# A change to a kernel

A Trainium2 kernel in Tile. Each change is traced through the code before it is run; then its result is given, and at the end why.

## The inputs

From the reference program:

~~~python
kernel_name = 'mk_macaron_d1_jaxref_r8_867f2d'
_drawn_inputs = setup_inputs
def setup_inputs(seed: int=0):
    np.random.seed(seed)
    _w = jnp.asarray
    def _L0_attn_setup():
        import jax, jax.numpy as jnp
        import numpy as np
        B, L, D = (2, 256, 128)
        H, HD = (16, 64)
        LD = 32
        key = jax.random.key(seed)
        ks = jax.random.split(key, 6)
        s = lambda fan_in: 1.0 / np.sqrt(fan_in)
        x_bld = jax.random.normal(ks[0], (B, L, D), dtype=jnp.float32)
        Wq = jax.random.normal(ks[1], (D, H, HD), dtype=jnp.float32) * s(D)
        Wkv_down = jax.random.normal(ks[2], (D, LD), dtype=jnp.float32) * s(D)
        Wk_up = jax.random.normal(ks[3], (LD, H, HD), dtype=jnp.float32) * s(LD)
        Wv_up = jax.random.normal(ks[4], (LD, H, HD), dtype=jnp.float32) * s(LD)
        Wout = jax.random.normal(ks[5], (H, HD, D), dtype=jnp.float32) * s(H * HD)
        return {'x_bld': x_bld, 'Wq': Wq, 'Wkv_down': Wkv_down, 'Wk_up': Wk_up, 'Wv_up': Wv_up, 'Wout': Wout}
    _L0_attn_in = _L0_attn_setup()
    def _L0_ffn_setup():
        import jax, jax.numpy as jnp
        import numpy as np
        INT4_QMAX = 7.0
        def simulate_quantize_int4(w):
            scale = jnp.max(jnp.abs(w)) / INT4_QMAX
            q = jnp.clip(jnp.round(w / scale), -8.0, 7.0)
            return q * scale
        key = jax.random.key(seed)
        k_x, k_w, k_bias, k_a, k_b = jax.random.split(key, 5)
        d_in, features, rank = (128, 128, 16)
        x = jax.random.normal(k_x, (4, 1024, d_in), dtype=jnp.float32)
        kernel = jax.random.normal(k_w, (d_in, features), dtype=jnp.float32)
        bias = jax.random.normal(k_bias, (features,), dtype=jnp.float32)
        a = jax.random.normal(k_a, (d_in, rank), dtype=jnp.float32) * (1.0 / np.sqrt(d_in))
        b = jax.random.normal(k_b, (rank, features), dtype=jnp.float32) * 0.01
        return {'x': x, 'kernel': kernel, 'bias': bias, 'a': a, 'b': b}
    _L0_ffn_in = _L0_ffn_setup()
    _d = {'L0_attn_x_bld': _L0_attn_in['x_bld'], 'L0_attn_Wq': _L0_attn_in['Wq'], 'L0_attn_Wkv_down': _L0_attn_in['Wkv_down'], 'L0_attn_Wk_up': _L0_attn_in['Wk_up'], 'L0_attn_Wv_up': _L0_attn_in['Wv_up'], 'L0_attn_Wout': _L0_attn_in['Wout'], 'L0_ffn_kernel': _L0_ffn_in['kernel'], 'L0_ffn_bias': _L0_ffn_in['bias'], 'L0_ffn_a': _L0_ffn_in['a'], 'L0_ffn_b': _L0_ffn_in['b']}
    _x0 = _d['L0_attn_x_bld']
    _d['L0_attn_x_bld'] = jax.random.normal(jax.random.fold_in(jax.random.key(seed), 1), (16, 512, 128), dtype=_x0.dtype)
    del _x0
    return _d
def setup_inputs(seed=0):
    import zlib
    import numpy as np
    out = dict(_drawn_inputs(seed))
    spreads = {}
    factors = {'L0_ffn_a': 8.0, 'L0_ffn_b': 8.0}
    for name, (base, spread) in spreads.items():
        noise = np.random.default_rng([zlib.crc32(name.encode()), seed]).standard_normal(out[name].shape)
        drawn = base * np.exp(spread * noise) if base else spread * noise
        out[name] = jnp.asarray(drawn.astype(out[name].dtype))
    for name, factor in factors.items():
        out[name] = (out[name] * factor).astype(out[name].dtype)
    return out
~~~

## The kernel

This version passes the check below.

~~~python
from contextlib import ExitStack
import concourse.bass as bass
import concourse.tile as tile
from concourse import bass_isa, mybir
from concourse.bass import ts
from concourse.masks import make_causal_mask, make_identity
from concourse._compat import with_exitstack
F32 = mybir.dt.float32
BF16 = mybir.dt.bfloat16
AF = mybir.ActivationFunctionType
ALU = mybir.AluOpType
AX = mybir.AxisListType
PSUM = bass.MemoryType.PSUM
P = 128
EPS = 1e-5
MASK = -1e30
ROUND = 12582912.0
@with_exitstack
def macaron_kernel(
    ctx: ExitStack,
    tc: tile.TileContext,
    x: bass.AP,
    wq_t: bass.AP,
    wkv: bass.AP,
    wk_t: bass.AP,
    wv_t: bass.AP,
    wout: bass.AP,
    ffn_w: bass.AP,
    ffn_bias: bass.AP,
    ffn_a_t: bass.AP,
    ffn_b: bass.AP,
    out: bass.AP,
):
    nc = tc.nc
    B, L, D = x.shape
    LD = wkv.shape[1]
    R = ffn_b.shape[0]
    HD = 64
    H = wq_t.shape[0] // HD
    NT = L // P
    NW = H * HD // P
    HG = P // LD
    NG = H // HG
    assert D == P and NT * P == L and L <= 512 and HG == 4 and H % HG == 0
    scale = HD**-0.5
    assert scale == 0.125
    const = ctx.enter_context(tc.tile_pool(name="const", bufs=1))
    small = ctx.enter_context(tc.tile_pool(name="small", bufs=6))
    io = ctx.enter_context(tc.tile_pool(name="io", bufs=3))
    act2 = ctx.enter_context(tc.tile_pool(name="act2", bufs=2))
    probs = ctx.enter_context(tc.tile_pool(name="probs", bufs=5))
    dram = ctx.enter_context(tc.tile_pool(name="dram", bufs=4, space=bass.MemoryType.DRAM))
    ps_x = ctx.enter_context(tc.tile_pool(name="ps_x", bufs=1, space=PSUM))
    ps_o = ctx.enter_context(tc.tile_pool(name="ps_o", bufs=1, space=PSUM))
    ps_m = ctx.enter_context(tc.tile_pool(name="ps_m", bufs=3, space=PSUM))
    nc.scalar.preload_act_table_set("natural_log_exp_and_others")
    def load_x(b):
        x_sb = io.tile([P, NT, D], F32, tag="x", name=f"x_{b}")
        nc.sync.dma_start(x_sb, x[b].rearrange("(t p) d -> p t d", p=P))
        return x_sb
    xs = {0: load_x(0)}
    w_sb = const.tile([P, D], F32, tag="w_sb", name="w_sb")
    nc.scalar.dma_start(w_sb, ffn_w)
    a_sb = const.tile([R, D], F32, tag="a_sb", name="a_sb")
    nc.scalar.dma_start(a_sb, ffn_a_t)
    b_sb = const.tile([R, D], F32, tag="b_sb", name="b_sb")
    nc.scalar.dma_start(b_sb, ffn_b)
    bias_sb = const.tile([P, D], F32, tag="bias_sb", name="bias_sb")
    nc.scalar.dma_start(bias_sb, ffn_bias.partition_broadcast(P))
    wkv_sb = const.tile([P, LD], F32, tag="wkv_sb", name="wkv_sb")
    nc.scalar.dma_start(wkv_sb, wkv)
    def load_heads(src, n, name):
        t = const.tile([P, NW, n], F32, tag=name, name=name)
        nc.sync.dma_start(t, src.rearrange("(t p) n -> p t n", p=P))
        return t
    wq_sb = load_heads(wq_t, D, "wq_sb")
    wk_sb = load_heads(wk_t, LD, "wk_sb")
    wv_sb = load_heads(wv_t, LD, "wv_sb")
    wo_sb = load_heads(wout, D, "wo_sb")
    ident = const.tile([P, P], F32, tag="ident", name="ident")
    make_identity(nc, ident)
    ident_b = const.tile([P, P], BF16, tag="ident_b", name="ident_b")
    nc.vector.tensor_copy(ident_b, ident)
    mask_w = const.tile([P, NT, P], BF16, tag="mask_w", name="mask_w")
    nc.gpsimd.memset(mask_w, 0.0)
    for h in range(HG):
        rows = slice(h * LD, (h + 1) * LD)
        nc.gpsimd.affine_select(
            mask_w[rows, :, :], mask_w[rows, :, :], pattern=[[-LD, NT], [1, P]],
            compare_op=ALU.is_ge, fill=MASK, base=0, channel_multiplier=-1,
        )
    eye_b = const.tile([P, LD], BF16, tag="eye_b", name="eye_b")
    for h in range(HG):
        rows = slice(h * LD, (h + 1) * LD)
        nc.vector.tensor_copy(eye_b[rows, :], ident[rows, ts(h, LD)])
    eye2_b = const.tile([P, 2, LD], BF16, tag="eye2_b", name="eye2_b")
    for k in range(2):
        nc.vector.tensor_copy(eye2_b[:, k, :], eye_b)
    ones_b = const.tile([P, P], BF16, tag="ones_b", name="ones_b")
    nc.vector.memset(ones_b, 1.0)
    ones_f = const.tile([P, LD], F32, tag="ones_f", name="ones_f")
    nc.vector.memset(ones_f, 1.0)
    terms = []
    for k in range(2):
        t3 = const.tile([P, NT, P], BF16, tag=f"terms{k}", name=f"terms{k}")
        nc.vector.memset(t3, 0.0)
        terms.append(t3)
    seven = const.tile([P, 1], F32, tag="seven", name="seven")
    nc.vector.memset(seven, 7.0)
    def split(v, n, name):
        c = const.tile([P, n], F32, tag=f"{name}_c", name=f"{name}_c")
        hi = const.tile([P, n], F32, tag=f"{name}_hi", name=f"{name}_hi")
        lo = const.tile([P, n], F32, tag=f"{name}_lo", name=f"{name}_lo")
        nc.vector.tensor_scalar(c, v, 4097.0, None, ALU.mult)
        nc.vector.tensor_tensor(hi, c, v, ALU.subtract)
        nc.vector.tensor_tensor(hi, c, hi, ALU.subtract)
        nc.vector.tensor_tensor(lo, v, hi, ALU.subtract)
        return hi, lo
    def divide(num, den, n, name):
        rden = const.tile([P, 1], F32, tag=f"{name}_r", name=f"{name}_r")
        nc.vector.reciprocal(rden, den)
        nden = const.tile([P, 1], F32, tag=f"{name}_n", name=f"{name}_n")
        nc.vector.tensor_scalar(nden, den, -1.0, None, ALU.mult)
        q = const.tile([P, n], F32, tag=f"{name}_q", name=f"{name}_q")
        nc.vector.tensor_scalar(q, num, rden, None, ALU.mult)
        q_hi, q_lo = split(q, n, f"{name}_sq")
        d_hi, d_lo = split(nden, 1, f"{name}_sd")
        rest = const.tile([P, n], F32, tag=f"{name}_e", name=f"{name}_e")
        nc.vector.scalar_tensor_tensor(rest, q_hi, d_hi, num, ALU.mult, ALU.add)
        nc.vector.scalar_tensor_tensor(rest, q_hi, d_lo, rest, ALU.mult, ALU.add)
        nc.vector.scalar_tensor_tensor(rest, q_lo, d_hi, rest, ALU.mult, ALU.add)
        nc.vector.scalar_tensor_tensor(rest, q_lo, d_lo, rest, ALU.mult, ALU.add)
        nc.vector.scalar_tensor_tensor(q, rest, rden, q, ALU.mult, ALU.add)
        return q
    wmax = const.tile([P, 1], F32, tag="wmax", name="wmax")
    nc.vector.tensor_reduce(wmax, w_sb, AX.X, ALU.max, apply_absolute_value=True)
    wmax_all = const.tile([P, 1], F32, tag="wmax_all", name="wmax_all")
    nc.gpsimd.partition_all_reduce(wmax_all, wmax, P, bass_isa.ReduceOp.max)
    qscale = divide(wmax_all, seven, 1, "qs")
    quant = divide(w_sb, qscale, D, "qw")
    nc.vector.tensor_scalar(quant, quant, ROUND, -ROUND, ALU.add, ALU.add)
    nc.vector.tensor_scalar(quant, quant, 7.0, -8.0, ALU.min, ALU.max)
    ab = ps_m.tile([P, 512], F32, tag="m", name="ab")
    nc.tensor.matmul(ab[:, :D], lhsT=a_sb, rhs=b_sb, start=True, stop=True)
    w_eff = const.tile([P, D], F32, tag="w_eff", name="w_eff")
    nc.vector.tensor_scalar(quant, quant, qscale, None, ALU.mult)
    nc.vector.tensor_tensor(w_eff, ab[:, :D], quant, ALU.add)
    nc.vector.tensor_scalar(w_eff, w_eff, 0.5, None, ALU.mult)
    nc.vector.tensor_scalar(bias_sb, bias_sb, 0.5, None, ALU.mult)
    wqk = const.tile([P, NW, 2, LD], F32, tag="wqk", name="wqk")
    acc = ps_x.tile([P, 2, 512], F32, tag="sx", name="wqk_ps")
    for t in range(NW):
        for r in range(2):
            rows = slice(r * HD, (r + 1) * HD)
            nc.tensor.matmul(
                acc[:, r, ts(t, LD)], lhsT=wq_sb[rows, t, :], rhs=wk_sb[rows, t, :],
                start=True, stop=True,
            )
    for r in range(2):
        nc.vector.tensor_scalar(
            wqk[:, :, r, :],
            acc[:, r, : NW * LD].rearrange("p (t c) -> p t c", c=LD),
            scale, None, ALU.mult,
        )
    wqk_flat = wqk.rearrange("p t r c -> p (t r c)")
    wvo = const.tile([P, NG, D], F32, tag="wvo", name="wvo")
    acc = ps_x.tile([P, 2, 512], F32, tag="tx", name="wvo_ps")
    for g in range(NG):
        for j in range(HG):
            t, r = divmod(g * HG + j, 2)
            rows = slice(r * HD, (r + 1) * HD)
            nc.tensor.matmul(
                acc[ts(j, LD), r, ts(g, D)], lhsT=wv_sb[rows, t, :], rhs=wo_sb[rows, t, :],
                start=True, stop=True,
            )
    for j in range(HG):
        nc.vector.tensor_copy(
            wvo[ts(j, LD), :, :],
            acc[ts(j, LD), j % 2, : NG * D].rearrange("p (g d) -> p g d", d=D),
        )
    wkv4 = const.tile([P, HG, LD], F32, tag="wkv4", name="wkv4")
    for j in range(HG):
        nc.vector.tensor_copy(wkv4[:, j, :], wkv_sb)
    wkv4_flat = wkv4.rearrange("p j c -> p (j c)")
    bias_bc = bias_sb.unsqueeze(1).to_broadcast([P, NT, D])
    def ln_stats(src, name, st, blocks):
        if "stats" not in st:
            st["stats"] = small.tile([P, NT, nc.vector.BN_STATS_DIM], F32, tag="stats", name=f"st_{name}")
            st["mv"] = small.tile([P, NT, 2], F32, tag="mv", name=f"mv_{name}")
        for t in blocks:
            nc.vector.bn_stats(st["stats"][:, t, :], src[:, t, :])
        for t in blocks:
            nc.vector.bn_aggr(st["mv"][:, t, :], st["stats"][:, t, :])
        if blocks[-1] == NT - 1:
            st["v"] = small.tile([P, NT], F32, tag="v", name=f"v_{name}")
            nc.gpsimd.tensor_scalar(st["v"], st["mv"][:, :, 1], EPS, 1.0, ALU.add, ALU.mult)
    def ln_rstd(name, st):
        v = st["v"]
        y = st["y"] = small.tile([P, NT], F32, tag="y", name=f"y_{name}")
        nc.scalar.activation(y, v, AF.Ln)
        nc.scalar.activation(y, y, AF.Exp, scale=-0.5)
        e = small.tile([P, NT], F32, tag="e", name=f"e_{name}")
        nc.gpsimd.tensor_tensor(e, y, y, ALU.mult)
        nc.gpsimd.tensor_tensor(e, e, v, ALU.mult)
        nc.gpsimd.tensor_scalar(e, e, -0.5, 1.5, ALU.mult, ALU.add)
        nc.gpsimd.tensor_tensor(y, y, e, ALU.mult)
    def ln_apply(src, name, st):
        xn = st["xn"] = act2.tile([P, NT, D], F32, tag="xn", name=f"xn_{name}")
        for t in range(NT):
            nc.vector.tensor_scalar(
                xn[:, t, :], src[:, t, :], st["mv"][:, t, 0:1], st["y"][:, t : t + 1],
                ALU.subtract, ALU.mult,
            )
    def ln_turn(name, st, tag):
        tp = ps_m.tile([P, 512], F32, tag="m", name=f"tp_{name}")
        for t in range(NT):
            nc.tensor.transpose(tp[:, ts(t, P)], st["xn"][:, t, :], ident)
        xnt = st["t"] = act2.tile([P, L], F32, tag=tag, name=f"{tag}_{name}")
        nc.scalar.copy(xnt, tp[:, :L])
    def ffn(xnt, src, name, tag, bufs):
        xb = act2.tile([P, NT, D], F32, tag="xb", name=f"xb_{name}")
        nc.gpsimd.tensor_tensor(xb, src, bias_bc, ALU.add)
        fp = ps_m.tile([P, NT, D], F32, tag="m", name=f"fp_{name}")
        for t in range(NT):
            nc.tensor.matmul(fp[:, t, :], lhsT=xnt[:, ts(t, P)], rhs=w_eff, start=True, stop=True)
        dst = io.tile([P, NT, D], F32, tag=tag, name=f"{tag}_{name}", bufs=bufs)
        nc.vector.tensor_tensor(dst, fp, xb, ALU.add)
        return dst
    def front(b, st):
        x_sb = xs.pop(b)
        if b + 1 < B:
            xs[b + 1] = load_x(b + 1)
        na, nb = f"a{b}", f"b{b}"
        a, c = {}, {}
        ln_stats(x_sb, na, a, (0, 1))
        yield
        ln_stats(x_sb, na, a, (2, 3))
        yield
        ln_rstd(na, a)
        yield
        ln_apply(x_sb, na, a)
        yield
        ln_turn(na, a, "xnt")
        yield
        yield
        x1 = st["x1"] = ffn(a["t"], x_sb, na, "x1", 6)
        yield
        ln_stats(x1, nb, c, (0, 1))
        yield
        ln_stats(x1, nb, c, (2, 3))
        yield
        ln_rstd(nb, c)
        yield
        ln_apply(x1, nb, c)
        yield
        yield
        ln_turn(nb, c, "xnt_b")
        xnt = c["t"]
        yield
        yield
        mp = ps_m.tile([P, 512], F32, tag="m", name=f"kt_ps_{b}")
        nc.tensor.matmul(mp[:, :L], lhsT=wkv4_flat, rhs=xnt, start=True, stop=True)
        kt = st["kt"] = act2.tile([P, L], F32, tag="kt", name=f"kt_{b}", bufs=3)
        nc.vector.tensor_copy(kt, mp[:, :L])
        yield
        yield
        mp = ps_m.tile([P, NT, LD], F32, tag="m", name=f"lat_ps_{b}")
        for t in range(NT):
            nc.tensor.matmul(mp[:, t, :], lhsT=xnt[:, ts(t, P)], rhs=wkv_sb, start=True, stop=True)
        lat = st["lat"] = act2.tile([P, NT, LD], F32, tag="lat", name=f"lat_{b}", bufs=3)
        nc.vector.tensor_copy(lat, mp)
        yield
        yield
        qt = st["qt"] = act2.tile([P, NG, L], F32, tag="qt", name=f"qt_{b}", bufs=3)
        for g in range(NG):
            mp = ps_m.tile([P, 512], F32, tag="m", name=f"qt_ps_{b}_{g}")
            nc.tensor.matmul(mp[:, :L], lhsT=wqk_flat[:, ts(g, P)], rhs=xnt, start=True, stop=True)
            nc.scalar.copy(qt[:, g, :], mp[:, :L])
            yield
            yield
    def tail(b, st):
        yp = ps_m.tile([P, NT, D], F32, tag="m", name=f"yp_{b}")
        for t in range(NT):
            for g in range(NG):
                nc.tensor.matmul(
                    yp[:, t, :], lhsT=st["ot"][:, g, ts(t, P)], rhs=wvo[:, g, :],
                    start=(g == 0), stop=(g == NG - 1),
                )
            if t < NT - 1:
                yield
                yield
                if t == 0:
                    yield
                    yield
        x2 = io.tile([P, NT, D], F32, tag="x2", name=f"x2_{b}")
        nc.vector.tensor_tensor(x2, yp, st["x1"], ALU.add)
        yield
        c, nm = {}, f"c{b}"
        ln_stats(x2, nm, c, (0, 1))
        yield
        ln_stats(x2, nm, c, (2, 3))
        yield
        ln_rstd(nm, c)
        yield
        ln_apply(x2, nm, c)
        yield
        yield
        yield
        yield
        ln_turn(nm, c, "xnt_c")
        yield
        yield
        yield
        yield
        x3 = ffn(c["t"], x2, nm, "x3", 3)
        nc.sync.dma_start(out[b].rearrange("(t p) d -> p t d", p=P), x3)
        yield
    S_CHUNKS = (((1, 0), (0, 256)), ((3, 0),), ((2, 0),))
    T_CHUNKS = (((0, 0, 256, 0), (1, 128, 128, 256)), ((0, 256, 256, 0), (1, 256, 256, 256)),
                ((2, 256, 256, 0), (3, 384, 128, 256)))
    T_COLS = (384, 512, 384)
    def s_parts(sc, st, g, c, pair):
        small_, large = [], []
        for s in range(NT):
            for k in range(2):
                h = 2 * pair + k
                rows = ts(h, LD)
                if c == 0:
                    dst = sc[:, k, 128:384].rearrange("p (u n) -> p u n", u=2)[:, :, ts(s, LD)]
                    eye = eye2_b[rows, :, :]
                else:
                    d = S_CHUNKS[c][0][0] * P
                    dst = sc[:, k, d + s * LD : d + (s + 1) * LD]
                    eye = eye_b[rows, :]
                small_.append((dst, mask_w[rows, s, :], eye, s == 0, False))
        for i, col in S_CHUNKS[c]:
            for k0 in range(0, (i + 1) * P, 256):
                n = min(256, (i + 1) * P - k0)
                for k in range(2):
                    rows = ts(2 * pair + k, LD)
                    large.append((sc[:, k, col + k0 : col + k0 + n], st["qt"][rows, g, ts(i, P)],
                                  st["kt"][rows, k0 : k0 + n], False, True))
        return small_, large
    def t_parts(sc, st, g, c, pair):
        small_, large = [], []
        for n_, (j, q0, n, col) in enumerate(T_CHUNKS[c]):
            for k in range(2):
                h = 2 * pair + k
                small_.append((sc[:, k, col : col + n], ones_b[h * LD : h * LD + 3, :],
                               st["rows", g][h * LD : h * LD + 3, q0 : q0 + n], n_ == 0, False))
            for k in range(2):
                rows = ts(2 * pair + k, LD)
                large.append((sc[:, k, col : col + n], st["kt"][rows, ts(j, P)],
                              st["qt"][rows, g, q0 : q0 + n], False, True))
        return small_, large
    def burst(s_unit, t_unit):
        lists = []
        if t_unit:
            st, g, c, pair = t_unit
            tx = ps_x.tile([P, 2, 512], F32, tag="tx", name=f"tx_{st['b']}_{g}_{c}_{pair}")
            lists.append(t_parts(tx, *t_unit))
        if s_unit:
            st, g, c, pair = s_unit
            sx = ps_x.tile([P, 2, 512], F32, tag="sx", name=f"sx_{st['b']}_{g}_{c}_{pair}")
            lists.append(s_parts(sx, *s_unit))
        for kind in range(2):
            seqs = [x[kind] for x in lists]
            for i in range(0, max(map(len, seqs), default=0), 2):
                for seq in seqs:
                    for dst, w, mv, first, last in seq[i : i + 2]:
                        nc.tensor.matmul(dst, lhsT=w, rhs=mv, start=first, stop=last, skip_group_check=True)
        if s_unit:
            st, g, c, pair = s_unit
            if ("nmax", g) not in st:
                st["nmax", g] = small.tile([P, NT, HG], F32, tag="nmax", name=f"nmax_{st['b']}_{g}")
            for i, col in S_CHUNKS[c]:
                nc.vector.tensor_reduce(
                    st["nmax", g][:, i, ts(pair, 2)], sx[:, :, col : col + (i + 1) * P], AX.X, ALU.max,
                    negate=True,
                )
        if t_unit:
            st, g, c, pair = t_unit
            if pair == 0:
                st["pt", g, c] = probs.tile([P, HG, 512], F32, tag="pt", name=f"pt_{st['b']}_{g}_{c}")
            pt = st["pt", g, c][:, ts(pair, 2), :]
            n = T_COLS[c]
            nc.scalar.activation(pt[:, :, :n], tx[:, :, :n], AF.Exp)
            if c != 1:
                diag = pt.rearrange("p h (u n) -> p h u n", u=2)[:, :, :, :P]
                nc.gpsimd.affine_select(
                    diag, diag, pattern=[[0, 2], [0, 2], [1, P]], compare_op=ALU.is_ge, fill=0.0,
                    base=0, channel_multiplier=-1,
                )
    def maxima(st, g, k):
        t3 = terms[k].rearrange("p i (h c) -> p i h c", c=LD)
        left = st["nmax", g]
        for r in range(3):
            nc.gpsimd.tensor_copy(t3[:, :, :, r], left)
            if r < 2:
                rest = small.tile([P, NT, HG], F32, tag=f"rest{r}", name=f"rest{r}_{st['b']}_{g}")
                nc.gpsimd.tensor_tensor(rest, left, t3[:, :, :, r], ALU.subtract)
                left = rest
    def maxima_t(st, g, k):
        tp = ps_m.tile([P, NT, P], BF16, tag="m", name=f"mt_{st['b']}_{g}")
        for i in range(NT):
            nc.tensor.transpose(tp[:, i, :], terms[k][:, i, :], ident_b)
        rows = st["rows", g] = act2.tile([P, NT * P], BF16, tag="rows", name=f"rows_{st['b']}_{g}", bufs=3)
        nc.scalar.copy(rows, tp.rearrange("p i q -> p (i q)"))
    def values(st, g, c):
        half = 0 if c == 0 else 1
        if c < 2:
            st["o_ps"] = ps_o.tile([P, 512], F32, tag="o", name=f"o_{st['b']}_{g}_{half}")
        o_ps, pt = st["o_ps"], st["pt", g, c]
        for n_, (j, q0, n, col) in enumerate(T_CHUNKS[c]):
            q = q0 - 256 * half
            for what in range(2):
                w = ones_f if what else st["lat"][:, j, :]
                for h in range(HG):
                    nc.tensor.matmul(
                        o_ps[ts(h, LD), 256 * what + q : 256 * what + q + n], lhsT=w,
                        rhs=pt[:, h, col : col + n], start=(c < 2 and n_ == 0 and not what),
                        stop=(c != 1 and n_ == 1), skip_group_check=True,
                    )
        if c == 1:
            return
        if half == 0:
            st["osb", g] = act2.tile([P, 2, 512], F32, tag="osb", name=f"osb_{st['b']}_{g}", bufs=4)
        nc.scalar.copy(st["osb", g][:, half, :], o_ps)
        if half:
            sums = dram.tile([HG, 2, 256], F32, tag="sums", name=f"sums_{st['b']}_{g}")
            for h in range(HG):
                nc.sync.dma_start(sums[h : h + 1], st["osb", g][h * LD : h * LD + 1, :, 256:])
            st["sums", g] = small.tile([P, HG * L // P], F32, tag="sum", name=f"sum_{st['b']}_{g}")
            nc.sync.dma_start(st["sums", g], sums.rearrange("h u n -> (h u n)").rearrange("(p n) -> p n", p=P))
    def reciprocals(st, g):
        rec = small.tile([P, HG * L // P], F32, tag="rec", name=f"rec_{st['b']}_{g}")
        nc.vector.reciprocal(rec, st["sums", g])
        recs = dram.tile([HG, L], F32, tag="recs", name=f"recs_{st['b']}_{g}")
        nc.sync.dma_start(recs.rearrange("h n -> (h n)").rearrange("(p n) -> p n", p=P), rec)
        rb = st["rb", g] = act2.tile([P, L], F32, tag="rb", name=f"rb_{st['b']}_{g}", bufs=3)
        for h in range(HG):
            nc.sync.dma_start(rb[ts(h, LD), :], recs[h : h + 1, :].partition_broadcast(LD))
    def normalise(st, g):
        if g == 0:
            st["ot"] = act2.tile([P, NG, L], F32, tag="ot", name=f"ot_{st['b']}")
        nc.gpsimd.tensor_tensor(
            st["ot"][:, g, :].rearrange("p (u n) -> p u n", u=2), st["osb", g][:, :, :256],
            st["rb", g].rearrange("p (u n) -> p u n", u=2), ALU.mult,
        )
    ctx.enter_context(tc.manual_schedule())
    states = [{"b": b} for b in range(B)]
    groups = [(states[b], g) for b in range(B) for g in range(NG)]
    N = len(groups)
    STEPS = 6
    LAG = 2
    for _ in front(0, states[0]):
        pass
    def at(n):
        return groups[n] if 0 <= n < N else None
    fronts, tails = [], []
    def advance(gens):
        for x in list(gens):
            if next(x, "done") == "done":
                gens.remove(x)
    WINDOW = NG * STEPS
    for step in range((N + LAG + 2) * STEPS):
        slot, r = divmod(step, STEPS)
        s_at, t_at = at(slot), at(slot - LAG)
        c = r // 2
        pair = r % 2
        burst((*s_at, c, 1 - pair) if s_at else None, (*t_at, c, pair) if t_at else None)
        w, phase = divmod(step, WINDOW)
        if phase == WINDOW - 4 and w + 2 < B or step == 0 and B > 1:
            b = w + 2 if step else 1
            fronts.append(front(b, states[b]))
        if phase == 0 and 0 <= w - 2 < B:
            tails.append(tail(w - 2, states[w - 2]))
        m_at = at(slot - 1)
        if m_at and r == 0:
            maxima(*m_at, slot % 2)
        if m_at and r == 2:
            maxima_t(*m_at, slot % 2)
        if r == 1 and at(slot - LAG - 1):
            values(*at(slot - LAG - 1), 2)
        if r == 0 and at(slot - LAG - 2):
            reciprocals(*at(slot - LAG - 2))
        if r == 4 and at(slot - LAG - 2):
            normalise(*at(slot - LAG - 2))
        if t_at and r in (3, 5):
            values(*t_at, r // 2 - 1)
        advance(fronts)
        advance(tails)
    for x in tails:
        for _ in x:
            pass
    for b in range(w - 1, B):
        for _ in tail(b, states[b]):
            pass
def kernel(
    L0_attn_x_bld, L0_attn_Wq, L0_attn_Wkv_down, L0_attn_Wk_up, L0_attn_Wv_up, L0_attn_Wout,
    L0_ffn_kernel, L0_ffn_bias, L0_ffn_a, L0_ffn_b,
):
    import numpy as np
    import concourse.bacc as bacc
    from concourse.bass_utils import run_bass_kernel_spmd
    def heads_first(w):
        w = np.asarray(w)
        return w.reshape(w.shape[0], -1).T
    wout = np.asarray(L0_attn_Wout)
    bias = np.asarray(L0_ffn_bias)
    ins = {
        "x": L0_attn_x_bld,
        "wq_t": heads_first(L0_attn_Wq),
        "wkv": L0_attn_Wkv_down,
        "wk_t": heads_first(L0_attn_Wk_up),
        "wv_t": heads_first(L0_attn_Wv_up),
        "wout": wout.reshape(-1, wout.shape[2]),
        "ffn_w": L0_ffn_kernel,
        "ffn_bias": bias.reshape(1, -1),
        "ffn_a_t": np.asarray(L0_ffn_a).T,
        "ffn_b": L0_ffn_b,
    }
    nc = bacc.Bacc("TRN2", target_bir_lowering=False, num_devices=1)
    arrays, args = {}, []
    for name, a in ins.items():
        a = np.ascontiguousarray(a)
        arrays[f"in_{name}_dram"] = a
        args.append(
            nc.dram_tensor(f"in_{name}_dram", a.shape, mybir.dt.from_np(a.dtype), kind="ExternalInput").ap()
        )
    shape = arrays["in_x_dram"].shape
    args.append(nc.dram_tensor("out_0_dram", shape, F32, kind="ExternalOutput").ap())
    with tile.TileContext(nc) as tc:
        macaron_kernel(tc, *args)
    r = run_bass_kernel_spmd(nc, [arrays], core_ids=[0])
    return r.results[0]["out_0_dram"]
~~~

## The check

Each version is built for the chip and then run in the instruction-level simulator with its race detector on. The run must end, and the outputs must be finite and agree with the reference within bounds. A version can fail by a data race, a semaphore race, a deadlock, NaN or inf, wrong values, a read of memory that it has not written, or a refusal by the build. The simulator fills memory that was never written with NaN and refuses most reads of bytes that still belong to an earlier tile. Tile gives a tile its slot at its first write; tiles of one tag take their slots in the order in which the code first writes them, while other ready work may be reordered; a deadlock over slots is found when the kernel is built. The race detector takes semaphore waits and drains, with what follows from them, as order. Queue order serves between TensorE's matmuls and transposes, except in the row-tile case below; on another engine it does not order a compute instruction's write after an earlier compute instruction's read, whatever the distance. It also counts as data races, when nothing orders them, two engines on one PSUM bank and 32-partition quadrant, reads included; two matmuls from different row tiles of one tiling mode into one bank and quadrant; and two Pool instructions in which different Q7 cores both read or both write the same 16 partitions, the cores being counted from each operand's start partition. A wait on an engine's compute instruction covers its earlier compute instructions. Most reads of SBUF or PSUM bytes last written under another tensor's name are refused, padding included.

## Change 1, to the kernel above

~~~diff
--- before.py
+++ after.py
@@ -53,6 +53,7 @@
     ps_x = ctx.enter_context(tc.tile_pool(name="ps_x", bufs=1, space=PSUM))
     ps_o = ctx.enter_context(tc.tile_pool(name="ps_o", bufs=1, space=PSUM))
     ps_m = ctx.enter_context(tc.tile_pool(name="ps_m", bufs=3, space=PSUM))
+    ctx.enter_context(tc.manual_schedule())
     nc.scalar.preload_act_table_set("natural_log_exp_and_others")
     def load_x(b):
         x_sb = io.tile([P, NT, D], F32, tag="x", name=f"x_{b}")
@@ -75,20 +76,22 @@
         return t
     wq_sb = load_heads(wq_t, D, "wq_sb")
     wk_sb = load_heads(wk_t, LD, "wk_sb")
+    xs[1] = load_x(1)
     wv_sb = load_heads(wv_t, LD, "wv_sb")
     wo_sb = load_heads(wout, D, "wo_sb")
     ident = const.tile([P, P], F32, tag="ident", name="ident")
     make_identity(nc, ident)
+    ones_b = const.tile([P, P], BF16, tag="ones_b", name="ones_b")
+    nc.vector.memset(ones_b, 1.0)
+    ones_f = const.tile([P, P], F32, tag="ones_f", name="ones_f")
+    nc.vector.memset(ones_f, 1.0)
+    terms = []
+    for k in range(2):
+        t3 = const.tile([P, NT, P], BF16, tag=f"terms{k}", name=f"terms{k}")
+        nc.vector.memset(t3, 0.0)
+        terms.append(t3)
     ident_b = const.tile([P, P], BF16, tag="ident_b", name="ident_b")
     nc.vector.tensor_copy(ident_b, ident)
-    mask_w = const.tile([P, NT, P], BF16, tag="mask_w", name="mask_w")
-    nc.gpsimd.memset(mask_w, 0.0)
-    for h in range(HG):
-        rows = slice(h * LD, (h + 1) * LD)
-        nc.gpsimd.affine_select(
-            mask_w[rows, :, :], mask_w[rows, :, :], pattern=[[-LD, NT], [1, P]],
-            compare_op=ALU.is_ge, fill=MASK, base=0, channel_multiplier=-1,
-        )
     eye_b = const.tile([P, LD], BF16, tag="eye_b", name="eye_b")
     for h in range(HG):
         rows = slice(h * LD, (h + 1) * LD)
@@ -96,17 +99,19 @@
     eye2_b = const.tile([P, 2, LD], BF16, tag="eye2_b", name="eye2_b")
     for k in range(2):
         nc.vector.tensor_copy(eye2_b[:, k, :], eye_b)
-    ones_b = const.tile([P, P], BF16, tag="ones_b", name="ones_b")
-    nc.vector.memset(ones_b, 1.0)
-    ones_f = const.tile([P, LD], F32, tag="ones_f", name="ones_f")
-    nc.vector.memset(ones_f, 1.0)
-    terms = []
-    for k in range(2):
-        t3 = const.tile([P, NT, P], BF16, tag=f"terms{k}", name=f"terms{k}")
-        nc.vector.memset(t3, 0.0)
-        terms.append(t3)
-    seven = const.tile([P, 1], F32, tag="seven", name="seven")
-    nc.vector.memset(seven, 7.0)
+    mask_w = const.tile([P, NT, P], BF16, tag="mask_w", name="mask_w")
+    nc.gpsimd.memset(mask_w, 0.0)
+    def masks():
+        for h in range(HG):
+            rows = slice(h * LD, (h + 1) * LD)
+            nc.gpsimd.affine_select(
+                mask_w[rows, :, :], mask_w[rows, :, :], pattern=[[-LD, NT], [1, P]],
+                compare_op=ALU.is_ge, fill=MASK, base=0, channel_multiplier=-1,
+            )
+    idle = ps_o.tile([P, 512], F32, tag="o", name="idle")
+    def keep_clock(n):
+        for _ in range(n):
+            nc.tensor.matmul(idle[:, :P], lhsT=ident, rhs=ident, start=True, stop=True)
     def split(v, n, name):
         c = const.tile([P, n], F32, tag=f"{name}_c", name=f"{name}_c")
         hi = const.tile([P, n], F32, tag=f"{name}_hi", name=f"{name}_hi")
@@ -116,15 +121,17 @@
         nc.vector.tensor_tensor(hi, c, hi, ALU.subtract)
         nc.vector.tensor_tensor(lo, v, hi, ALU.subtract)
         return hi, lo
-    def divide(num, den, n, name):
+    def divisor(den, name):
         rden = const.tile([P, 1], F32, tag=f"{name}_r", name=f"{name}_r")
         nc.vector.reciprocal(rden, den)
         nden = const.tile([P, 1], F32, tag=f"{name}_n", name=f"{name}_n")
         nc.vector.tensor_scalar(nden, den, -1.0, None, ALU.mult)
+        return (rden, *split(nden, 1, f"{name}_sd"))
+    def divide(num, den, n, name):
+        rden, d_hi, d_lo = den
         q = const.tile([P, n], F32, tag=f"{name}_q", name=f"{name}_q")
         nc.vector.tensor_scalar(q, num, rden, None, ALU.mult)
         q_hi, q_lo = split(q, n, f"{name}_sq")
-        d_hi, d_lo = split(nden, 1, f"{name}_sd")
         rest = const.tile([P, n], F32, tag=f"{name}_e", name=f"{name}_e")
         nc.vector.scalar_tensor_tensor(rest, q_hi, d_hi, num, ALU.mult, ALU.add)
         nc.vector.scalar_tensor_tensor(rest, q_hi, d_lo, rest, ALU.mult, ALU.add)
@@ -132,56 +139,70 @@
         nc.vector.scalar_tensor_tensor(rest, q_lo, d_lo, rest, ALU.mult, ALU.add)
         nc.vector.scalar_tensor_tensor(q, rest, rden, q, ALU.mult, ALU.add)
         return q
-    wmax = const.tile([P, 1], F32, tag="wmax", name="wmax")
-    nc.vector.tensor_reduce(wmax, w_sb, AX.X, ALU.max, apply_absolute_value=True)
-    wmax_all = const.tile([P, 1], F32, tag="wmax_all", name="wmax_all")
-    nc.gpsimd.partition_all_reduce(wmax_all, wmax, P, bass_isa.ReduceOp.max)
-    qscale = divide(wmax_all, seven, 1, "qs")
-    quant = divide(w_sb, qscale, D, "qw")
-    nc.vector.tensor_scalar(quant, quant, ROUND, -ROUND, ALU.add, ALU.add)
-    nc.vector.tensor_scalar(quant, quant, 7.0, -8.0, ALU.min, ALU.max)
-    ab = ps_m.tile([P, 512], F32, tag="m", name="ab")
-    nc.tensor.matmul(ab[:, :D], lhsT=a_sb, rhs=b_sb, start=True, stop=True)
+    seven = const.tile([P, 1], F32, tag="seven", name="seven")
+    nc.vector.memset(seven, 7.0)
+    seven = divisor(seven, "qs")
     w_eff = const.tile([P, D], F32, tag="w_eff", name="w_eff")
-    nc.vector.tensor_scalar(quant, quant, qscale, None, ALU.mult)
-    nc.vector.tensor_tensor(w_eff, ab[:, :D], quant, ALU.add)
-    nc.vector.tensor_scalar(w_eff, w_eff, 0.5, None, ALU.mult)
-    nc.vector.tensor_scalar(bias_sb, bias_sb, 0.5, None, ALU.mult)
+    def largest_weight():
+        wmax = const.tile([P, 1], F32, tag="wmax", name="wmax")
+        nc.vector.tensor_reduce(wmax, w_sb, AX.X, ALU.max, apply_absolute_value=True)
+        tp = ps_m.tile([P, 512], F32, tag="m", name="wmax_t")
+        nc.tensor.transpose(tp[:1, :P], wmax, ident)
+        top = const.tile([1, 1], F32, tag="wtop", name="wtop")
+        nc.vector.tensor_reduce(top, tp[:1, :P], AX.X, ALU.max)
+        row = const.tile([1, P], F32, tag="wrow", name="wrow")
+        nc.vector.tensor_scalar(row, ones_f[:1, :], top, None, ALU.mult)
+        tp = ps_m.tile([P, 512], F32, tag="m", name="wrow_t")
+        nc.tensor.transpose(tp[:, :1], row, ident[:1, :1])
+        wmax_all = const.tile([P, 1], F32, tag="wmax_all", name="wmax_all")
+        nc.vector.tensor_copy(wmax_all, tp[:, :1])
+        return wmax_all
+    def quantised(qscale, ab):
+        quant = divide(w_sb, divisor(qscale, "qw"), D, "qw")
+        nc.vector.tensor_scalar(quant, quant, ROUND, -ROUND, ALU.add, ALU.add)
+        nc.vector.tensor_scalar(quant, quant, 7.0, -8.0, ALU.min, ALU.max)
+        nc.vector.tensor_scalar(quant, quant, qscale, None, ALU.mult)
+        nc.vector.tensor_tensor(w_eff, ab[:, :D], quant, ALU.add)
+        nc.vector.tensor_scalar(w_eff, w_eff, 0.5, None, ALU.mult)
     wqk = const.tile([P, NW, 2, LD], F32, tag="wqk", name="wqk")
-    acc = ps_x.tile([P, 2, 512], F32, tag="sx", name="wqk_ps")
-    for t in range(NW):
+    wqk_flat = wqk.rearrange("p t r c -> p (t r c)")
+    wqk_ps = ps_x.tile([P, 2, 512], F32, tag="sx", name="wqk_ps")
+    def query_weights():
+        for t in range(NW):
+            for r in range(2):
+                rows = slice(r * HD, (r + 1) * HD)
+                nc.tensor.matmul(
+                    wqk_ps[:, r, ts(t, LD)], lhsT=wq_sb[rows, t, :], rhs=wk_sb[rows, t, :],
+                    start=True, stop=True,
+                )
+    def query_weights_out():
+        for r in range(2):
+            nc.vector.tensor_scalar(
+                wqk[:, :, r, :],
+                wqk_ps[:, r, : NW * LD].rearrange("p (t c) -> p t c", c=LD),
+                scale, None, ALU.mult,
+            )
+    wvo = const.tile([P, NG, D], F32, tag="wvo", name="wvo")
+    def value_weights():
         for r in range(2):
             rows = slice(r * HD, (r + 1) * HD)
-            nc.tensor.matmul(
-                acc[:, r, ts(t, LD)], lhsT=wq_sb[rows, t, :], rhs=wk_sb[rows, t, :],
-                start=True, stop=True,
-            )
-    for r in range(2):
-        nc.vector.tensor_scalar(
-            wqk[:, :, r, :],
-            acc[:, r, : NW * LD].rearrange("p (t c) -> p t c", c=LD),
-            scale, None, ALU.mult,
-        )
-    wqk_flat = wqk.rearrange("p t r c -> p (t r c)")
-    wvo = const.tile([P, NG, D], F32, tag="wvo", name="wvo")
-    acc = ps_x.tile([P, 2, 512], F32, tag="tx", name="wvo_ps")
-    for g in range(NG):
+            acc = ps_m.tile([P, 512], F32, tag="m", name=f"wvo_ps{r}")
+            for g in range(NG):
+                for j in range(r, HG, 2):
+                    nc.tensor.matmul(
+                        acc[ts(j, LD), ts(g, D)], lhsT=wv_sb[rows, (g * HG + j) // 2, :],
+                        rhs=wo_sb[rows, (g * HG + j) // 2, :], start=True, stop=True,
+                    )
+            for j in range(r, HG, 2):
+                nc.vector.tensor_copy(
+                    wvo[ts(j, LD), :, :], acc[ts(j, LD), : NG * D].rearrange("p (g d) -> p g d", d=D)
+                )
+            yield
+    wkv4 = const.tile([P, HG, LD], F32, tag="wkv4", name="wkv4")
+    wkv4_flat = wkv4.rearrange("p j c -> p (j c)")
+    def latent_weights():
         for j in range(HG):
-            t, r = divmod(g * HG + j, 2)
-            rows = slice(r * HD, (r + 1) * HD)
-            nc.tensor.matmul(
-                acc[ts(j, LD), r, ts(g, D)], lhsT=wv_sb[rows, t, :], rhs=wo_sb[rows, t, :],
-                start=True, stop=True,
-            )
-    for j in range(HG):
-        nc.vector.tensor_copy(
-            wvo[ts(j, LD), :, :],
-            acc[ts(j, LD), j % 2, : NG * D].rearrange("p (g d) -> p g d", d=D),
-        )
-    wkv4 = const.tile([P, HG, LD], F32, tag="wkv4", name="wkv4")
-    for j in range(HG):
-        nc.vector.tensor_copy(wkv4[:, j, :], wkv_sb)
-    wkv4_flat = wkv4.rearrange("p j c -> p (j c)")
+            nc.vector.tensor_copy(wkv4[:, j, :], wkv_sb)
     bias_bc = bias_sb.unsqueeze(1).to_broadcast([P, NT, D])
     def ln_stats(src, name, st, blocks):
         if "stats" not in st:
@@ -228,8 +249,8 @@
         return dst
     def front(b, st):
         x_sb = xs.pop(b)
-        if b + 1 < B:
-            xs[b + 1] = load_x(b + 1)
+        if b + 2 < B:
+            xs[b + 2] = load_x(b + 2)
         na, nb = f"a{b}", f"b{b}"
         a, c = {}, {}
         ln_stats(x_sb, na, a, (0, 1))
@@ -315,7 +336,7 @@
         x3 = ffn(c["t"], x2, nm, "x3", 3)
         nc.sync.dma_start(out[b].rearrange("(t p) d -> p t d", p=P), x3)
         yield
-    S_CHUNKS = (((1, 0), (0, 256)), ((3, 0),), ((2, 0),))
+    S_CHUNKS = (((3, 0),), ((1, 0), (0, 256)), ((2, 0),))
     T_CHUNKS = (((0, 0, 256, 0), (1, 128, 128, 256)), ((0, 256, 256, 0), (1, 256, 256, 256)),
                 ((2, 256, 256, 0), (3, 384, 128, 256)))
     T_COLS = (384, 512, 384)
@@ -325,7 +346,7 @@
             for k in range(2):
                 h = 2 * pair + k
                 rows = ts(h, LD)
-                if c == 0:
+                if len(S_CHUNKS[c]) == 2:
                     dst = sc[:, k, 128:384].rearrange("p (u n) -> p u n", u=2)[:, :, ts(s, LD)]
                     eye = eye2_b[rows, :, :]
                 else:
@@ -353,15 +374,20 @@
                 large.append((sc[:, k, col : col + n], st["kt"][rows, ts(j, P)],
                               st["qt"][rows, g, q0 : q0 + n], False, True))
         return small_, large
-    def burst(s_unit, t_unit):
+    def burst(s_unit, t_unit, odd):
         lists = []
+        s_tag, t_tag = "sx", "tx"
+        if odd and not t_unit:
+            s_tag = "tx"
+        if odd and not s_unit:
+            t_tag = "sx"
         if t_unit:
             st, g, c, pair = t_unit
-            tx = ps_x.tile([P, 2, 512], F32, tag="tx", name=f"tx_{st['b']}_{g}_{c}_{pair}")
+            tx = ps_x.tile([P, 2, 512], F32, tag=t_tag, name=f"tx_{st['b']}_{g}_{c}_{pair}")
             lists.append(t_parts(tx, *t_unit))
         if s_unit:
             st, g, c, pair = s_unit
-            sx = ps_x.tile([P, 2, 512], F32, tag="sx", name=f"sx_{st['b']}_{g}_{c}_{pair}")
+            sx = ps_x.tile([P, 2, 512], F32, tag=s_tag, name=f"sx_{st['b']}_{g}_{c}_{pair}")
             lists.append(s_parts(sx, *s_unit))
         for kind in range(2):
             seqs = [x[kind] for x in lists]
@@ -414,7 +440,7 @@
         for n_, (j, q0, n, col) in enumerate(T_CHUNKS[c]):
             q = q0 - 256 * half
             for what in range(2):
-                w = ones_f if what else st["lat"][:, j, :]
+                w = ones_f[:, :LD] if what else st["lat"][:, j, :]
                 for h in range(HG):
                     nc.tensor.matmul(
                         o_ps[ts(h, LD), 256 * what + q : 256 * what + q + n], lhsT=w,
@@ -422,6 +448,9 @@
                         stop=(c != 1 and n_ == 1), skip_group_check=True,
                     )
         if c == 1:
+            return
+        if direct(st, g):
+            outputs(st, g, half)
             return
         if half == 0:
             st["osb", g] = act2.tile([P, 2, 512], F32, tag="osb", name=f"osb_{st['b']}_{g}", bufs=4)
@@ -432,6 +461,16 @@
                 nc.sync.dma_start(sums[h : h + 1], st["osb", g][h * LD : h * LD + 1, :, 256:])
             st["sums", g] = small.tile([P, HG * L // P], F32, tag="sum", name=f"sum_{st['b']}_{g}")
             nc.sync.dma_start(st["sums", g], sums.rearrange("h u n -> (h u n)").rearrange("(p n) -> p n", p=P))
+    def direct(st, g):
+        return st["b"] == B - 1 and g >= NG - 2
+    def outputs(st, g, half):
+        rec = act2.tile([P, 256], F32, tag="late", name=f"late_{g}_{half}")
+        nc.vector.reciprocal(rec, st["o_ps"][:, 256:])
+        nc.vector.tensor_tensor(turned(st)[:, g, ts(half, 256)], st["o_ps"][:, :256], rec, ALU.mult)
+    def turned(st):
+        if "ot" not in st:
+            st["ot"] = act2.tile([P, NG, L], F32, tag="ot", name=f"ot_{st['b']}")
+        return st["ot"]
     def reciprocals(st, g):
         rec = small.tile([P, HG * L // P], F32, tag="rec", name=f"rec_{st['b']}_{g}")
         nc.vector.reciprocal(rec, st["sums", g])
@@ -441,19 +480,85 @@
         for h in range(HG):
             nc.sync.dma_start(rb[ts(h, LD), :], recs[h : h + 1, :].partition_broadcast(LD))
     def normalise(st, g):
-        if g == 0:
-            st["ot"] = act2.tile([P, NG, L], F32, tag="ot", name=f"ot_{st['b']}")
         nc.gpsimd.tensor_tensor(
-            st["ot"][:, g, :].rearrange("p (u n) -> p u n", u=2), st["osb", g][:, :, :256],
+            turned(st)[:, g, :].rearrange("p (u n) -> p u n", u=2), st["osb", g][:, :, :256],
             st["rb", g].rearrange("p (u n) -> p u n", u=2), ALU.mult,
         )
-    ctx.enter_context(tc.manual_schedule())
+    def last_tail(st):
+        b = st["b"]
+        yp = ps_m.tile([P, NT, D], F32, tag="m", name=f"yp_{b}")
+        def project(g):
+            for t in range(NT):
+                nc.tensor.matmul(
+                    yp[:, t, :], lhsT=st["ot"][:, g, ts(t, P)], rhs=wvo[:, g, :],
+                    start=(g == 0 and t == 0), stop=(g == NG - 1), skip_group_check=True,
+                )
+        for g in range(NG - 1):
+            project(g)
+            yield
+        project(NG - 1)
+        x2 = io.tile([P, NT, D], F32, tag="x2", name=f"x2_{b}")
+        stats = small.tile([P, NT, nc.vector.BN_STATS_DIM], F32, tag="stats", name=f"st_c{b}")
+        mv = small.tile([P, NT, 2], F32, tag="mv", name=f"mv_c{b}")
+        nc.vector.tensor_tensor(x2, yp, st["x1"], ALU.add)
+        for t in range(NT):
+            nc.vector.bn_stats(stats[:, t, :], x2[:, t, :])
+        for t in range(NT):
+            nc.vector.bn_aggr(mv[:, t, :], stats[:, t, :])
+        v, y, e = (small.tile([P, NT], F32, tag=k, name=f"{k}_c{b}") for k in "vye")
+        nc.vector.tensor_scalar(v, mv[:, :, 1], EPS, 1.0, ALU.add, ALU.mult)
+        nc.scalar.activation(y, v, AF.Ln)
+        nc.scalar.activation(y, y, AF.Exp, scale=-0.5)
+        nc.vector.tensor_tensor(e, y, y, ALU.mult)
+        nc.vector.tensor_tensor(e, e, v, ALU.mult)
+        nc.vector.tensor_scalar(e, e, -0.5, 1.5, ALU.mult, ALU.add)
+        nc.vector.tensor_tensor(y, y, e, ALU.mult)
+        xn = act2.tile([P, NT, D], F32, tag="xn", name=f"xn_c{b}")
+        xnt = act2.tile([P, NT, P], F32, tag="xnt_c", name=f"xnt_c_c{b}")
+        tps = [ps_m.tile([P, 2, P], F32, tag="m", name=f"tp_c{b}_{u}") for u in range(2)]
+        fp = ps_o.tile([P, NT, D], F32, tag="o", name=f"fp_c{b}")
+        x3 = io.tile([P, NT, D], F32, tag="x3", name=f"x3_c{b}")
+        for t in range(NT):
+            nc.vector.tensor_scalar(xn[:, t, :], x2[:, t, :], mv[:, t, 0:1], y[:, t : t + 1], ALU.subtract, ALU.mult)
+        nc.vector.tensor_tensor(x2, x2, bias_bc, ALU.add)
+        for t in range(NT):
+            nc.tensor.transpose(tps[t // 2][:, t % 2, :], xn[:, t, :], ident)
+        for u in range(2):
+            nc.scalar.copy(xnt[:, ts(u, 2), :], tps[u])
+        for t in range(NT):
+            nc.tensor.matmul(fp[:, t, :], lhsT=xnt[:, t, :], rhs=w_eff, start=True, stop=True)
+        for u in range(2):
+            nc.vector.tensor_tensor(x3[:, ts(u, 2), :], fp[:, ts(u, 2), :], x2[:, ts(u, 2), :], ALU.add)
+            queue = nc.scalar if u else nc.sync
+            queue.dma_start(out[b].rearrange("(t p) d -> p t d", p=P)[:, ts(u, 2), :], x3[:, ts(u, 2), :])
+        yield
     states = [{"b": b} for b in range(B)]
     groups = [(states[b], g) for b in range(B) for g in range(NG)]
     N = len(groups)
     STEPS = 6
-    LAG = 2
-    for _ in front(0, states[0]):
+    LAG = 10
+    first = front(0, states[0])
+    keep_clock(14)
+    next(first)
+    next(first)
+    next(first)
+    wmax_all = largest_weight()
+    qscale = divide(wmax_all, seven, 1, "qs")
+    query_weights()
+    next(first)
+    next(first)
+    masks()
+    ab = ps_m.tile([P, 512], F32, tag="m", name="ab")
+    nc.tensor.matmul(ab[:, :D], lhsT=a_sb, rhs=b_sb, start=True, stop=True)
+    nc.vector.tensor_scalar(bias_sb, bias_sb, 0.5, None, ALU.mult)
+    quantised(qscale, ab)
+    keep_clock(10)
+    next(first)
+    query_weights_out()
+    latent_weights()
+    next(first)
+    keep_clock(14)
+    for _ in first:
         pass
     def at(n):
         return groups[n] if 0 <= n < N else None
@@ -463,38 +568,44 @@
             if next(x, "done") == "done":
                 gens.remove(x)
     WINDOW = NG * STEPS
-    for step in range((N + LAG + 2) * STEPS):
+    LAST = N * STEPS + LAG
+    for step in range(LAST + 2):
         slot, r = divmod(step, STEPS)
-        s_at, t_at = at(slot), at(slot - LAG)
-        c = r // 2
+        t_slot, t_r = divmod(step - LAG, STEPS)
+        s_at, t_at = at(slot), at(t_slot)
         pair = r % 2
-        burst((*s_at, c, 1 - pair) if s_at else None, (*t_at, c, pair) if t_at else None)
+        if s_at or t_at:
+            burst((*s_at, r // 2, 1 - pair) if s_at else None, (*t_at, t_r // 2, pair) if t_at else None, pair)
         w, phase = divmod(step, WINDOW)
         if phase == WINDOW - 4 and w + 2 < B or step == 0 and B > 1:
             b = w + 2 if step else 1
             fronts.append(front(b, states[b]))
-        if phase == 0 and 0 <= w - 2 < B:
+        if step == 2 * STEPS:
+            fronts.append(value_weights())
+        if phase == 0 and 0 <= w - 2 < B - 1:
             tails.append(tail(w - 2, states[w - 2]))
         m_at = at(slot - 1)
         if m_at and r == 0:
             maxima(*m_at, slot % 2)
         if m_at and r == 2:
             maxima_t(*m_at, slot % 2)
-        if r == 1 and at(slot - LAG - 1):
-            values(*at(slot - LAG - 1), 2)
-        if r == 0 and at(slot - LAG - 2):
-            reciprocals(*at(slot - LAG - 2))
-        if r == 4 and at(slot - LAG - 2):
-            normalise(*at(slot - LAG - 2))
-        if t_at and r in (3, 5):
-            values(*t_at, r // 2 - 1)
+        p_at = at(t_slot - 1)
+        if t_r == 1 and p_at:
+            values(*p_at, 2)
+        if t_r == 0 and at(t_slot - 2) and not direct(*at(t_slot - 2)):
+            reciprocals(*at(t_slot - 2))
+        if t_r == 4 and at(t_slot - 2) and not direct(*at(t_slot - 2)):
+            normalise(*at(t_slot - 2))
+        if t_at and t_r in (3, 5):
+            values(*t_at, t_r // 2 - 1)
         advance(fronts)
         advance(tails)
+        if not s_at:
+            advance(tails)
+        if step == LAST - 2:
+            tails.append(last_tail(states[B - 1]))
     for x in tails:
         for _ in x:
-            pass
-    for b in range(w - 1, B):
-        for _ in tail(b, states[b]):
             pass
 def kernel(
     L0_attn_x_bld, L0_attn_Wq, L0_attn_Wkv_down, L0_attn_Wk_up, L0_attn_Wv_up, L0_attn_Wout,
~~~

### Trace

1. Hunks in diff order.
- `manual_schedule()` moves to the top.
- `xs[1] = load_x(1)` is added, and `front` loads `b + 2` (tag `x`, 3 slots).
- The `ones_b`, `ones_f`, `terms` and `mask_w` writes move. `ones_f` becomes [P,P]. The mask selects go into `masks()`.
- `idle` (tag `o`, the single `ps_o` slot) and `keep_clock` are new.
- `divide` is split into `divisor` and `divide`.
- The Pool all-reduce becomes two PE transposes through tag `m`.
- `wqk`, `wvo` and `wkv4` become helpers. The `wvo` PSUM moves from `tx` to two `m` tiles.
- `S_CHUNKS` is reordered, and `s_parts` tests `len(S_CHUNKS[c]) == 2`.
- `burst` may swap the tags `sx`/`tx`.
- `direct`, `outputs`, `turned` and `last_tail` are new. `last_tail` uses tags `m`, `o`, `x2`, `x3`, `xn` and `xnt_c`.
- `LAG` becomes 10 steps, and the driver loop and its ending change.

2. Prologue order. B=16, NT=4, NG=4, N=64. Three `next(first)` calls give both stats blocks and `ln_rstd`; two more give `ln_apply` and `ln_turn`. `quantised` then writes `w_eff`, and `bias_sb` is halved before it. Call 6 is an empty yield. Call 7 is `ffn`, which reads `w_eff` and `bias_bc`, both written. `latent_weights()` precedes the `kt` matmul (call 15). `query_weights_out()` precedes the `qt` matmuls and the first `sx` burst. `masks()` precedes step 0.

3. Is the new maximum legal? `tp[:1, :P]` takes [P,1] transposed to one row. `row` is [1,P], transposed with `ident[:1, :1]` into `tp[:, :1]`. Vector reads one PSUM operand per instruction. The const tags are distinct: `qs_sd_*`, `qs_sq_*`, `qw_sd_*`, `qw_sq_*`. `ones_f[:1, :]` has 128 columns and was memset. Closed.

4. Could the new `wvo` placement put two row tiles in one bank? For r=0 only `wv_sb[0:64]` feeds `wvo_ps0`; for r=1 only rows 64:128 feed `wvo_ps1`. Output quadrants are j=r and j=r+2, and only those are read. The generator is appended at step 12 and finishes at 14; the first `wvo` read is tail(0) at step 48. Closed.

5. `S_CHUNKS`. With c=0 the chunk is i=3, so d=384 and the mask goes to columns 384:512, the diagonal block. With c=1 the two-block form uses `eye2_b` over 128:384, which holds the diagonals of i=1 and i=0. Each bank k gets `start` at s=0 only, and one row tile h=2·pair+k. The reduces cover exactly 512, 256+128 and 384 columns. Closed.

6. Is `rows` ready for T? Group n has its maxima complete at step 6n+5, `maxima` at 6n+6, `maxima_t` at 6n+8, and T starts at 6n+10. Closed by `divmod(step - LAG, STEPS)`. `pt` has 5 slots, and each is written over two steps and read two steps after the second write. Fronts: front(1) starts at step 0 and writes `qt` g=0 at step 18, needed at 24; front(2) starts at 20 and writes it at 38, needed at 48. `x`: front(b) takes the slot of x(b-1), whose last read is in the seventh call of front(b-1), long before. Closed.

7. Middle tails. `normalise` of group 4b+3 falls at t_slot 4b+5, t_r 4, which is step 24b+44. tail(b) starts at 24b+48. Closed.

8. Tag swap. While no T unit exists (steps 0 to 9), odd steps use `tx`; at step 10 both exist and tags are `sx` and `tx`. Each earlier tile has its reader in the same burst, so its release never depends on later code. Closed.

9. The ending. LAST = 64·6+10 = 394, and the loop covers steps 0..395. Group 63 is in T at steps 388..393. `values(63, 0)` is at t_r=3, step 391. `values(63, 1)` is at t_r=5, step 393, and opens `st["o_ps"]`, the only slot of tag `o`. `values(63, 2)` needs t_r == 1 with `p_at` = group 63: step-10 = 385, so step 395. That call finishes the accumulation and runs `outputs(st, 3, 1)`, writing `ot[:, 3, 256:512]`.

10. When does `last_tail` run? `if step == LAST - 2: tails.append(...)` stands after the advances of step 392. For every step from 384 on `s_at` is None, so `advance(tails)` runs twice per step.
- Step 393: `project(0)`, then `project(1)`.
- Step 394, first advance: `project(2)` and yield.
- Step 394, second advance: the for loop ends, and `project(NG - 1)` runs with everything after it, up to the final yield.

This all precedes step 395 in the code.

11. Inputs of the early projections. Group 62's `outputs` half 1 comes at step 389. Group 61 is normalised at step 392, group 60 at 386. g=0,1,2 are written. `project(3)` reads `ot[:, 3, ts(t, P)]` for t=2,3, columns 256:512, which `outputs` writes only at step 395. That is a read of unwritten columns.

12. Is anything met even earlier, in the slots? In the same advance, `fp = ps_o.tile(..., tag="o")` is first written by `nc.tensor.matmul(fp[:, t, :], ...)`. `ps_o` has `bufs=1`. The slot belongs to `o_15_3_1`, first written at step 393. That tile's accessors include the `values(63, 2)` matmuls and the two Vector reads in `outputs`, all traced at step 395. The release needs them all.

13. Under `manual_schedule()` the order traced is the order kept. TensorE meets the `fp` matmuls first; they wait for the release of `o_15_3_1`, which waits for TensorE matmuls queued behind them. The Vector stream has the same shape: the `x3` adds read `fp` and stand before the `outputs` reciprocal, which the release also needs. Neither can move.

14. Could another `o` slot exist? No: bufs=1, and the tile is a whole bank. `sx` and `tx` take 4 banks, `o` 1 and `m` 3, which is all 8. `idle` was last written in the prologue and plays no part. The `m` tag at step 394 holds `yp_15`, with tail(14)'s `fp` finished in its 21st call (first advance of step 394), so both `tps` tiles find slots. That tag does not block.

15. Weighing. Two faults come from one cause, `last_tail` running one step ahead of the last `values`. The slot cycle on tag `o` is certain in the kept order and is found while the kernel is built, so it comes before the simulator could meet the unwritten columns of `ot`. If the builder did let the later matmuls and the Vector reads in `outputs` pass ahead of the `fp` matmuls and the `x3` adds, the unwritten read would be the failure instead. The forecast is a deadlock over the `ps_o` slot.

Verdict before the run: it deadlocks (chance of passing: 4 in 100).

### Result

The version deadlocked.

~~~text
DeadlockException: Deadlock detected!
Tile fp_c15_18044 (needed by I-18057, InstMatmult from kernel.py::529) is waiting for a slot of tag 'o' of pool 'ps_o' (bufs=1); all of that tag's slots are held by o_15_3_1_17974.
If the tiles on a line above must be live at the same time, raise bufs= for their tag or give some of them another tag.
  line 644, in kernel: with tile.TileContext(nc) as tc:
~~~

## Trying a fix

Steps 12 and 13 found it: fp_c15_18044, needed by I-18057, waits for the single 'o' slot (bufs=1) held by o_15_3_1_17974. Appending last_tail after step 393 traces values(63, 2) first, which also supplies step 11's missing ot columns.

~~~diff
--- before.py
+++ after.py
@@ -603,5 +603,5 @@
         if not s_at:
             advance(tails)
-        if step == LAST - 2:
+        if step == LAST - 1:
             tails.append(last_tail(states[B - 1]))
     for x in tails:
~~~

Step 394 projects groups 0 and 1. Step 395 runs values(63, 2) and outputs before its two advances, so project(3) reads written columns and fp finds the 'o' slot released. Tag m needs four tiles at the end, but fp of tail(14) is added away before tps. No count or space grows. The remaining risk is a race or wrong value in the long change that the deadlock hid. Chance of passing: 88 in 100.

The patched version passed the check.

The pass confirms that moving the append by one step clears the slot deadlock and that the order it leaves raises no second fault; the patched version was not run on a chip. It cures the fault: the last `values` call now precedes the `fp` matmuls. It gives up placing `project(2)` ahead of that call. Hunks were not tested one by one.

## Why change 1 failed

The deciding rule is that a slot is freed only after its tile's last access, so with one slot a new tile's first write has to be placed after that access. It comes from the check's slot rules and the message, with the traced order kept under `manual_schedule()`.

Before the change the last `tail` ran after the step loop, behind every `values` call, and its `ffn` took its PSUM tile from tag `m`, not `o`.

On a chip. The build stops while the instructions are being ordered, so no program exists and nothing reaches a chip.

The trace in hindsight. The forecast was right. Steps 9, 10 and 12 decided it and hold: `values(63, 2)` at step 395, the body of `last_tail` at the second advance of step 394, and one `o` slot.

Step 13 rested on `manual_schedule()` keeping the traced order, which no printed line defines; the message bears it out.

Step 11's second fault, `project(3)` traced before columns 256:512 of `ot[:, 3]` are written, stands in the code but was not run, since the build stopped first. The patched version lacks it: there `outputs` precedes `project(3)` within step 395.

To carry over. When a generator is started by step number under a kept order, and it takes a tile of a tag whose slots are all held (here `bufs=1`), count its advances per step (here two) and check that a holder's last access is traced before the new tile's first write.
